# A change to a kernel

A Trainium2 kernel in raw Bass. Each change is traced through the code before it is run; then its result is given, and at the end why.

## The inputs

The reference program's inputs, by name, type and shape:

~~~text
L0_attn_x: float32 [16, 256, 128]
L0_attn_Wq: float32 [128, 128]
L0_attn_bq: float32 [128]
L0_attn_Wk: float32 [128, 128]
L0_attn_bk: float32 [128]
L0_attn_Wv: float32 [128, 128]
L0_attn_bv: float32 [128]
L0_attn_Wo: float32 [128, 128]
L0_attn_bo: float32 [128]
L0_ffn_norm1_w: float32 [128]
L0_ffn_norm2_w: float32 [128]
L0_ffn_wq: float32 [128, 128]
L0_ffn_wk: float32 [128, 128]
L0_ffn_wv: float32 [128, 128]
L0_ffn_wo: float32 [128, 128]
L0_ffn_router_w: float32 [128, 8]
L0_ffn_sh_gate: float32 [128, 256]
L0_ffn_sh_up: float32 [128, 256]
L0_ffn_sh_down: float32 [256, 128]
L0_ffn_e_gate: float32 [8, 128, 256]
L0_ffn_e_up: float32 [8, 128, 256]
L0_ffn_e_down: float32 [8, 256, 128]
L1_attn_W: float32 [400, 128]
L1_ffn_router_w: float32 [8, 128]
L1_ffn_router_b: float32 [8]
L1_ffn_experts_inter: float32 [7, 128, 512]
L1_ffn_experts_out: float32 [7, 512, 128]
~~~

## The kernel

This version passes the check below. Parts that the changes do not touch are left out, as marked.

~~~python
from contextlib import ExitStack
import concourse.bass as bass
from concourse import mybir
import numpy as np
F32 = mybir.dt.float32
F16 = mybir.dt.float16
BF16 = mybir.dt.bfloat16
I32 = mybir.dt.int32
U32 = mybir.dt.uint32
ALU = mybir.AluOpType
ACT = mybir.ActivationFunctionType
AX = mybir.AxisListType
ds = bass.ds
P = 128
NB, S, D = 16, 256, 128
NT = NB * S
NTILE = NT // P
TC = S // P
H, DH = 16, 8
NG, NJ = 4, 4
NE = 8
# ... lines 22 to 62 left out
        self.eng, self.sem, self.per, self.b, self.k = eng, sem, per, b, 0
# ... lines 64 to 107 left out
        elif k in (5, 11):
            lk(dve.tensor_reduce(m[k // 11], p2 if k == 11 else pr, AX.X, ALU.max))
        elif k in (6, 12):
            lk(dve.tensor_tensor(sc, p2 if k == 12 else pr, wide(m[k // 12]), ALU.is_equal))
        elif k in (7, 13):
            lk(dve.tensor_tensor(sc, sc, pri, ALU.mult))
        elif k in (8, 14):
            lk(dve.tensor_reduce(two, sc, AX.X, ALU.max))
        elif k in (9, 15):
# ... lines 117 to 120 left out
        elif k in (16, 18):
            lk(dve.tensor_scalar(one, m[k // 18], 0.0, None, ALU.is_gt))
        elif k in (17, 19):
# ... lines 124 to 126 left out
def semaphores(nc, ctx, held=()):
    taken = list(held)
    def clear():
        nc.clear_and_free_semaphores(taken)
        nc.all_engine_barrier()
    def take(name):
        taken.append(nc.alloc_semaphore(name))
        return taken[-1]
    ctx.callback(clear)
    return take
SOFT_STEPS = 2 * NB
SHIFT_LAST = 31
# ... lines 139 to 141 left out
SOFT_AT = {"T": -43, "QK": -37, "V": -31, "PR": 46, "MXb": 2, "OTb": 29, "MXa": -8, "YT": 43, "OTa": 22}
def soft_layers(nc, X, XB, cst, QK, Vx, weights, experts, split, arriving, w, cstb, dram):
    NU, NS, NPT = H // 2, H, 8
    NPART, LIFT_FROM = 3 * (NE + 1), 4
    STEPS = range(-3, SOFT_STEPS + 2)
    with ExitStack() as ctx:
        take = semaphores(nc, ctx, arriving.semaphores)
        def sb(name, shape, dt):
            return ctx.enter_context(nc.sbuf_tensor(f"{name}S", shape, dt))
        def pb(name, shape, dt):
            return ctx.enter_context(nc.psum_tensor(f"{name}S", shape, dt))
        def sem(name):
            return take(f"{name}S")
# ... lines 155 to 159 left out
        mv = sb("mv", [P, TC, 2], F32)
        ve = sb("ve", [P, 2, TC], F32)
        rs = sb("rs", [P, 2, TC], F32)
# ... lines 163 to 184 left out
        s_rs = sem("s_rs")
# ... lines 186 to 210 left out
        def held_before(name, t):
            ring = BANK_B if name in BANK_B else BANK_A
            place = 24 * t + SOFT_AT[name]
            held = [(24 * b + SOFT_AT[n], n, b) for n in ring for b in range(SOFT_STEPS)]
            held = [h for h in held if h[0] < place]
# ... lines 216 to 228 left out
        def _(sp):
            def shift(t, a):
                reach(sp, free["MXb" if a else "MXa"], t + 1)
                sp.dma_start(QK[SHIFT_LAST:P:32, t % 3, 2 * a:2 * a + 2, 0, :], nm[:, a, :]).then_inc(s_sh[a], 16)
# ... lines 233 to 265 left out
        def _(pool):
            pool.memset(half[:], -0.5).then_inc(s_half, 1)
            pool.wait_ge(s_half, 1)
            def normalized(t):
                kind, b = t // NB, t % NB
                pool.wait_ge(s_ve, t + 1)
                pool.tensor_tensor(rs[:, 0:kind + 1, :], ve[:, 0:kind + 1, :], half[:, 0:kind + 1, :], ALU.pow)\
                    .then_inc(s_rs, 1)
                pool.wait_ge(s_rs, t + 1)
# ... lines 275 to 283 left out
            def split_low(t):
                whole, halves = part_of(t)
                pool.wait_ge(s_high, t - LIFT_FROM + 1)
                pool.tensor_tensor(halves[1], whole, halves[0], ALU.subtract).then_inc(s_split, 1)
# ... lines 288 to 298 left out
            def late_weights(k):
# ... lines 300 to 305 left out
                elif k == 3:
                    pool.tensor_scalar(route0[:], route0[:], float(LIFT), None, ALU.mult).then_inc(s_late, 1)
# ... lines 308 to 314 left out
                elif k == 6:
                    pool.tensor_copy(cstb[:, 0:P], cst[:, C_IDENT:C_IDENT + P]).then_inc(s_late, 1)
                elif k == 7:
                    pool.tensor_copy(cstb[:, P:2 * P], cst[:, C_LATE:C_LATE + P]).then_inc(s_late, 1)
# ... lines 319 to 330 left out
        def _(act):
# ... lines 332 to 344 left out
            def high(t):
                reach(act, full["QK"], t + 1)
                ps = bank("QK").rearrange("p (a s) -> p a s", a=2)
# ... lines 348 to 360 left out
            def lift(t):
# ... lines 362 to 364 left out
                act.activation(whole, whole, ACT.Copy, scale=float(LIFT)).then_inc(s_lift, 1)
# ... lines 366 to 404 left out
        def _(dve):
            def moments(t):
# ... lines 407 to 412 left out
                for c in range(TC):
                    dve.bn_stats(stats[:, c, :], rows_of(X, b)[c]).then_inc(s_ln, 1)
                for c in range(TC):
                    dve.wait_ge(s_ln, 4 * t + c + 1)
                    dve.bn_aggr(mv[:, c, :], stats[:, c, :]).then_inc(s_ln, 1)
# ... lines 418 to 423 left out
            def low(t):
                dve.wait_ge(s_hi, t + 1)
                ps = bank("QK").rearrange("p (a s) -> p a s", a=2)
# ... lines 427 to 446 left out
            def take_out(t):
                kind, b = t // NB, t % NB
                dve.wait_ge(full["PR"], t + 1)
                ps = bank("PR")[:, 0:TC * D].rearrange("p (c d) -> p c d", c=TC)
# ... lines 451 to 454 left out
                else:
                    dve.wait_ge(s_y, t + 1)
                    xt = XB[:, b * TC:b * TC + TC, :]
                    dve.tensor_tensor(xt, xt, ps, ALU.add).then_inc(free["PR"], 1)
# ... lines 459 to 467 left out
            def largest(t, n):
# ... lines 469 to 473 left out
                dve.tensor_reduce(mxs[:, u // 4, :, at], score_ps[:, n % 2, :].rearrange("p (c s) -> p c s", c=TC),
                                  AX.X, ALU.max).then_inc(s_max, 1)
# ... lines 476 to 494 left out
        def _(pe):
# ... lines 496 to 550 left out
            def both_scores(t, u):
# ... lines 552 to 557 left out
                for k in range(2):
# ... lines 559 to 565 left out
                    for c in range(TC):
                        rows = slice(c * P, (c + 1) * P)
                        cols = slice(c * S, (c + 1) * S)
                        if has(t + 1):
                            part = slice(band, band + SHIFT_LAST)
                            scored = pe.matmul(score_ps[:, k, cols], QK[part, new, g, 0, rows], QK[part, new, g, 1, :],
                                               start=True, stop=True)
                        if has(t):
                            part = slice(other, other + 32)
# ... lines 575 to 624 left out
POWER_AT = {"T": -14, "CS": -7, "QK": -13, "V": -10, "OT0": 14, "OT2": 13, "OT1": 15, "RT": 32, "RL": 33}
MULT_BY_DVE = ()
def power_layer(nc, X, cst, cstb, QK, Vx, w, Y, chosen, router, bias, yd, wi, wo, dram):
    NU, NE, NA, NW, WD, WU = H // 2, 4, 4, 12, 4 * P, 6 * P
    EXPERTS, EARLY = 8, (NB - 2) * TC
    STEPS = range(-3, NB + 5)
    AWAKE, AGAIN = {("T", 0): 24, ("QK", 0): 3, ("V", 0): 5, ("CS", 0): 4, ("QK", 1): 3, ("V", 1): 5, "scores": 6}, 2
    with ExitStack() as ctx:
        take = semaphores(nc, ctx)
        def sb(name, shape, dt):
            return ctx.enter_context(nc.sbuf_tensor(f"{name}P", shape, dt))
        def pb(name, banks):
            return ctx.enter_context(nc.psum_tensor(f"{name}P", [P, banks, 512], F32))
        def sem(name):
            return take(f"{name}P")
# ... lines 640 to 644 left out
        mv = sb("mv", [P, TC, 2], F32)
        rs = sb("rs", [P, TC], F32)
# ... lines 647 to 659 left out
        far = sb("far", [P, H, DH + 1], F32)
# ... lines 661 to 679 left out
        s_rs = sem("s_rs")
# ... lines 681 to 717 left out
        def held_before(name, t):
# ... lines 719 to 721 left out
            held = [((NU * b + POWER_AT[n], order.index(n)), n, b) for n in ring for b in range(NB)]
            held = [h for h in held if h[0] < at]
# ... lines 724 to 749 left out
        def _(sp):
# ... lines 751 to 765 left out
            rows = yd.rearrange("(t p) d -> p t d", p=P)
            def store(t):
                sp.wait_ge(s_Y, t + 1)
                part = slice(t * TC, t * TC + TC)
                sp.dma_start(rows[:, part, 0:D], Y[:, part, :]).then_inc(s_stored, 16)
            sp.wait_ge(s_zero, 5)
            for t in STEPS:
                if t == 1:
                    sp.dma_start(wi[:], dram["L1_ffn_experts_inter"].rearrange("e d f -> d e f")).then_inc(s_w, 16)
# ... lines 775 to 786 left out
        def _(pool):
# ... lines 788 to 795 left out
            def normalized(t, c):
                if c == 0:
                    pool.wait_ge(s_rs, 2 * t + 2)
                    reach(pool, full["T"], t)
                pool.tensor_scalar(y[:, c, :], batch_rows(t)[c], mv[:, c, 0:1], rs[:, c:c + 1],
                                   ALU.subtract, ALU.mult).then_inc(s_y, 1)
            def normalized_out(t, c):
# ... lines 803 to 805 left out
                pool.tensor_scalar(tmp[:, c, :], yn[:, c, :], pmv[:, c, 0:1], prs[:, c:c + 1],
                                   ALU.subtract, ALU.mult).then_inc(s_tmp, 1)
# ... lines 808 to 829 left out
        def _(act):
# ... lines 831 to 854 left out
            def in_root(t):
                act.wait_ge(s_ln, 4 * t + 4)
                reach(act, s_y, 2 * t)
                act.activation(lv[:, 0, :], mv[:, :, 1], ACT.Ln, bias=eps[:, 1:2]).then_inc(s_rs, 1)
                act.wait_ge(s_rs, 2 * t + 1)
                act.activation(rs[:], lv[:, 0, :], ACT.Exp, scale=-0.5).then_inc(s_rs, 1)
# ... lines 861 to 887 left out
            def odds():
                act.wait_ge(s_choose, chosen.SHIFTED)
                part = chosen.pr[:, 0:EARLY, :]
                act.activation(part, part, ACT.Exp).then_inc(s_odds, 1)
# ... lines 892 to 931 left out
        def _(dve):
            def moments(t):
# ... lines 934 to 936 left out
                for c in range(TC):
                    dve.wait_ge(s_ln, 4 * t + c + 1)
                    dve.bn_aggr(mv[:, c, :], stats[:, c, :]).then_inc(s_ln, 1)
            def low(t):
                dve.wait_ge(s_hi, t + 1)
                dve.tensor_tensor(HL[:, t % 3, 1:4:2, :], bank("QK").rearrange("p (a s) -> p a s", a=2),
                                  HL[:, t % 3, 0:3:2, :], ALU.subtract).then_inc(free["QK"], 1)
            def log_gates(t):
# ... lines 945 to 947 left out
                dve.scalar_tensor_tensor(lg[:], x, 0.0, ge[:], ALU.min, ALU.subtract).then_inc(free["V"], 1)
            def decay_rows(t):
                dve.wait_ge(s_part, t + 1)
                reach(dve, s_m, 96 * t)
                dve.tensor_tensor(rest[:], bank("CS")[0:H, 0:S], parts[:, 0, :], ALU.subtract).then_inc(free["CS"], 1)
# ... lines 953 to 955 left out
                dve.tensor_tensor(parts[:, 2, :], rest[:], parts[:, 1, :], ALU.subtract).then_inc(s_rest, 1)
# ... lines 957 to 986 left out
            def normalize_late(t):
                dve.wait_ge(full["OT1"], t + 1)
                dve.wait_ge(free["OT2"], t + 1)
                dve.tensor_tensor(far[:], turned("OT1")[:, :, 0:DH + 1], far[:], ALU.add).then_inc(free["OT1"], 1)
# ... lines 991 to 1069 left out
        def _(pe):
# ... lines 1071 to 1111 left out
            late = cstb[:, P:2 * P].unsqueeze(1).to_broadcast([P, 4, P])
# ... lines 1113 to 1125 left out
            def near_blocks(n):
# ... lines 1127 to 1131 left out
                for k in range(2):
                    g = 2 * (u // NJ) + k
                    for c in range(TC):
                        rows = slice(c * P, (c + 1) * P)
# ... lines 1136 to 1144 left out
            def score_rows(u):
                band = 32 * ((u + 1) % NJ)
                return slice(band, band + SHIFT_LAST)
# ... lines 1148 to 1171 left out
            for t in STEPS:
                for u in range(NU):
# ... lines 1174 to 1179 left out
                    for name, place in POWER_AT.items():
# ... lines 1181 to 1190 left out
                        elif name == "QK":
                            project(b)
                        elif name == "V":
                            values(b)
                        elif name == "CS":
                            cumulate(b)
                        elif name == "RT":
                            route_turn(b)
                        elif name == "RL":
# ... lines 1200 to 1210 left out
class Arriving:
    CHUNKS = (0, 2, 8, 16, 24, NTILE)
    def __init__(self, nc, sb):
# ... lines 1214 to 1216 left out
        self.s_x = [nc.alloc_semaphore(f"s_x{k}") for k in range(len(self.CHUNKS) - 1)]
        self.s_flat = nc.alloc_semaphore("s_flat")
        self.semaphores = self.s_x + [self.s_flat]
    def wait_for_tokens(self, eng, tile):
        if tile in self.CHUNKS:
            eng.wait_ge(self.s_x[self.CHUNKS.index(tile)], 16)
def load_weights(nc, cst, arriving, X, QK, Vx, w, weights, dram):
    with ExitStack() as ctx:
        take = semaphores(nc, ctx)
        def sem(name):
            return take(name)
        names = ["wq0", "wk0", "wv0", "wo0", "wq2", "wk2", "wv2"]
        rows = ctx.enter_context(nc.sbuf_tensor("rows", [P, len(names), D], F32))
# ... lines 1230 to 1245 left out
        def _(sp):
            for k, src in enumerate([dram["L0_attn_Wq"], dram["L0_attn_Wk"], dram["L0_attn_Wv"], dram["L0_attn_Wo"]]):
                sp.dma_start(rows[:, k, :], src).then_inc(s_rows, 16)
            xt = dram["L0_attn_x"].rearrange("b (c p) d -> p (b c) d", p=P)
            for k, (at, to) in enumerate(zip(arriving.CHUNKS, arriving.CHUNKS[1:])):
                sp.dma_start(X[:, at:to, :], xt[:, at:to, :]).then_inc(arriving.s_x[k], 16)
                if k == 0:
                    sp.dma_start(rows[:, 4:7, :], dram["L1_attn_W"][0:3 * D, :].rearrange("(a p) d -> p a d", a=3))\
# ... lines 1254 to 1256 left out
            sp.dma_start(weights[1]["wo"][:], dram["L0_ffn_wo"]).then_inc(arriving.s_flat, 16)
# ... lines 1258 to 1282 left out
        def _(pe):
            pe.wait_ge(s_rows, 128)
            for k in range(len(names)):
                pe.transpose(turned[:, k, 0:P], rows[:, k, :], cst[:, 0:P]).then_inc(s_turned, 1)
            pe.transpose(turned[:, 7, 0:H + NE], gates[:], cst[0:H + NE, 0:H + NE]).then_inc(s_turned, 1)
            pe.wait_ge(s_spread, 1)
            pe.matmul(turned[:, 0, 0:D], spread_v[:], weights[0]["wo"][:], start=True, stop=False)
# ... lines 1290 to 1294 left out
        def _(dve):
            for k, name in enumerate(("wq", "wk", "wv", "wo")):
# ... lines 1297 to 1308 left out
            dve.wait_ge(s_turned, 8)
            dve.tensor_copy(weights[2]["wv"][:, 0:D], turned[:, 6, 0:P])
            dve.tensor_copy(weights[2]["wv"][:, D:D + H].rearrange("p (j a k) -> p a j k", j=NJ, a=2),
                            turned[:, 7, 0:H].rearrange("p (a j k) -> p a j k", j=NJ, a=2))
            dve.tensor_copy(w["router1"][:], turned[:, 7, H:H + NE])
            dve.wait_ge(s_out, 1)
# ... lines 1315 to 1321 stand in the diff
        def sb(name, shape, dt=F32):
            return ctx.enter_context(nc.sbuf_tensor(f"t{name}1", shape, dt))
        def sem(name):
            return take(f"t{name}1")
        c8 = [P, T, NE]
        sc, sel, m, one, two, mask = chosen.sc, chosen.sel, chosen.m, chosen.one, chosen.two, chosen.mask
        s_v = sem("s_v")
# ... lines 1329 to 1333 left out
        s_clear = sem("s_clear")
# ... lines 1335 to 1345 left out
        whole = sb("whole", [P, 2 * T], I32)
        part = sb("part", [P, 2, 2 * T], I32)
        place = sb("place", [P, 2, 2 * T])
        in_row = sb("in_row", [P, 2 * T, P], BF16)
        in_tile = sb("in_tile", [P, 2 * T, NSLOT], BF16)
        found = sb("found", [P, 2 * T, 2, NSLOT], BF16)
        who = sb("who", [P, 2, NSLOT])
        empty = sb("empty", [P, NSLOT])
        late = sb("late", [P, NSLOT])
        number = sb("number", [P, NSLOT])
        to = sb("to", [P, 2, NSLOT])
        ok = sb("ok", [P, T])
        ps = ctx.enter_context(nc.psum_tensor("tps", [P, 4, 512], F32))
        block = ctx.enter_context(nc.Block())
        def wide(ap):
            return ap.unsqueeze(2).to_broadcast(c8)
        def row(at):
            return cst[:, at:at + NE].unsqueeze(1).to_broadcast(c8)
        marks = {}
        @block.vector
        def _(dve):
            lk = Link(dve, s_v, 0, 0)
            for k in range(chosen.COUNT):
                if k == chosen.SHIFTED:
                    marks["pr"] = lk.k
                    dve.wait_ge(s_a, 1)
                chosen.step(dve, lk, cst, LATE, k)
            marks["mask"] = lk.k
            dve.wait_ge(s_p, 2)
            dve.wait_ge(s_zero, 4)
            lk(dve.tensor_copy(totals[:], ps[:, 1, 0:T * NE].rearrange("p (t e) -> p e t", e=NE)))
            for e in range(NE):
                lk(dve.tensor_tensor_scan(prefix[:, e, :], totals[:, e, :], zeros[:], 0.0, ALU.add, ALU.add))
            lk(dve.tensor_tensor(prefix[:], prefix[:], totals[:], ALU.subtract))
            lk(dve.tensor_tensor(ranks[:], ps[:, 0, 0:T * NE].rearrange("p (t e) -> p t e", e=NE),
                                 prefix[:].rearrange("p e t -> p t e"), ALU.add))
            for c in range(2):
                lk(dve.tensor_tensor(sc[:], sel[:, c, :, :], ranks[:], ALU.mult))
                lk(dve.tensor_reduce(one[:], sc[:], AX.X, ALU.add))
                lk(dve.tensor_tensor(sc[:], sel[:, c, :, :], row(C_BASE), ALU.mult))
                lk(dve.tensor_reduce(two[:], sc[:], AX.X, ALU.add))
                lk(dve.scalar_tensor_tensor(slot[:, c, :], one[:], -1.0, two[:], ALU.add, ALU.add))
                lk(dve.tensor_scalar(ok[:], one[:], float(CAP), None, ALU.is_le))
                lk(dve.scalar_tensor_tensor(ok[:], one[:], 1.0, ok[:], ALU.is_ge, ALU.mult))
                lk(dve.scalar_tensor_tensor(ok[:], two[:], float(CAP * (NE - 1)), ok[:], ALU.is_lt, ALU.mult))
                lk(dve.tensor_tensor(weight[:, :, c], ok[:], m[:, c, :], ALU.mult))
                lk(dve.tensor_scalar(ok[:], ok[:], -float(BEYOND), float(BEYOND), ALU.mult, ALU.add))
                lk(dve.scalar_tensor_tensor(slot[:, c, :], slot[:, c, :], 0.0, ok[:], ALU.max, ALU.add))
            marks["weight"] = lk.k
            lk(dve.tensor_copy(whole[:], slot[:].rearrange("p c t -> p (c t)")))
            lk(dve.tensor_scalar(part[:, 0, :], whole[:], 7, None, ALU.logical_shift_right),
               dve.tensor_scalar(part[:, 1, :], whole[:], P - 1, None, ALU.bitwise_and))
            lk(dve.tensor_copy(place[:], part[:]))
            lk(dve.tensor_scalar(away[:], place[:, 1, 0:BY_ACT], -1.0, None, ALU.mult))
            marks["away"] = lk.k
            lk(dve.tensor_tensor(in_tile[:], cst[:, C_Q:C_Q + NSLOT].unsqueeze(1).to_broadcast([P, 2 * T, NSLOT]),
                                 place[:, 0, :].unsqueeze(2).to_broadcast([P, 2 * T, NSLOT]), ALU.is_equal))
            lk(dve.tensor_tensor(found[:, :, 0, :], in_tile[:],
                                 cst[:, C_Q + 1:C_Q + 1 + 2 * T].unsqueeze(2).to_broadcast([P, 2 * T, NSLOT]),
                                 ALU.mult),
               dve.tensor_scalar(found[:, :, 1, :], in_tile[:], cst[:, C_P:C_P + 1], None, ALU.mult))
            for n in range(8):
                for t in range(max(n * T // 4, BY_ACT), (n + 1) * T // 4):
                    lk.also(dve.tensor_scalar(in_row[:, t, :], q16[:], place[:, 1, t:t + 1], None, ALU.is_equal))
                marks["in_row", n] = lk.k
            lk(dve.tensor_tensor(one[:], sel[:, 0, :, NE - 1], m[:, 0, :], ALU.mult))
            lk(dve.tensor_tensor(two[:], sel[:, 1, :, NE - 1], m[:, 1, :], ALU.mult))
            lk(dve.tensor_tensor(noop[:], one[:], two[:], ALU.add))
            dve.wait_ge(s_p, 3)
            lk(dve.tensor_copy(who[:].rearrange("p a n -> p (a n)"), ps[:, 3, 0:2 * NSLOT]))
            lk(dve.tensor_scalar(empty[:], who[:, 0, :], 0.0, float(BEYOND), ALU.is_equal, ALU.mult),
               dve.tensor_scalar(late[:], who[:, 0, :], T + 0.5, -float(NT), ALU.is_gt, ALU.mult),
               dve.tensor_scalar(pick[:, :, 0], who[:, 0, :], T + 0.5, None, ALU.is_lt),
               dve.tensor_scalar(pick[:, :, 1], who[:, 0, :], T + 0.5, None, ALU.is_gt),
               dve.scalar_tensor_tensor(number[:], who[:, 0, :], float(P), who[:, 1, :], ALU.mult, ALU.add))
# ... lines 1421 to 1426 stand in the diff
            pool.memset(zeros[:], 0.0).then_inc(s_zero, 1)
            pool.tensor_copy(tri[:], cst[:, C_TRI:C_TRI + 2 * P]).then_inc(s_zero, 1)
# ... lines 1429 to 1434 stand in the diff
            act.activation(chosen.pr[:, LATE, :], chosen.pr[:, LATE, :], ACT.Exp).then_inc(s_a, 1)
            act.wait_ge(s_v, marks["away"])
            for t in range(BY_ACT):
                if t >= 2:
                    act.wait_ge(s_row, t - 1)
                act.activation(off[:, t % 2, :], cst[:, C_Q:C_Q + P], ACT.Abs, bias=away[:, t:t + 1]).then_inc(s_off, 1)
# ... lines 1441 to 1443 left out
        def _(sp):
            sp.wait_ge(s_zero, 1)
            span = od.rearrange("(k p r) d -> k p (r d)", p=P, r=1024 // D)
            for k in range(span.shape[0]):
                sp.dma_start(span[k], zero[:]).then_inc(s_clear, 16)
            sp.wait_ge(s_v, marks["weight"])
            sp.dma_start(yd.rearrange("(t p) d -> p t d", p=P)[:, :, D:D + 2], weight[:]).then_inc(s_clear, 16)
            sp.wait_ge(s_clear, 16 * (span.shape[0] + 1))
        @block.tensor
        def _(pe):
            pe.wait_ge(s_v, marks["mask"])
            pe.wait_ge(s_zero, 3)
            flat = mask[:].rearrange("p t e -> p (t e)")
            pe.matmul(ps[:, 0, 0:T * NE], tri[:, 0:P], flat, start=True, stop=True).then_inc(s_p, 1)
            pe.matmul(ps[:, 1, 0:T * NE], tri[:, P:2 * P], flat, start=True, stop=True)\
              .then_inc(s_p, 1)
            for t in range(2 * T):
                if t % (T // 4) == 0:
                    pe.wait_ge(s_v, marks["in_row", t // (T // 4)])
                if t < BY_ACT:
                    pe.wait_ge(s_row, t + 1)
                last = pe.matmul(ps[:, 3, 0:2 * NSLOT], in_row[:, t, :],
# ... lines 1466 to 1468 left out
CAP = NT // NE
NSLOT = CAP * (NE - 1) // P
BEYOND = 1 << 20
def gated_layer(nc, X, XB, cst, cstb, split, norm, router):
    NBLK, TB, EX, FC = 8, 4, NE + 1, F0 // P
# ... lines 1474 to 1476 left out
    STEPS = range(-1, NBLK + 1)
    with ExitStack() as ctx:
        take = semaphores(nc, ctx)
        def sb(name, shape, dt=F32):
            return ctx.enter_context(nc.sbuf_tensor(f"g{name}", shape, dt))
        def sem(name):
            return take(f"g{name}")
# ... lines 1484 to 1510 left out
        mv = sb("mv", [P, TB, 2])
        ve = sb("ve", [P, TB])
        rs = sb("rs", [P, TB])
# ... lines 1514 to 1540 left out
        s_rs = sem("s_rs")
# ... lines 1542 to 1544 left out
        def has(t):
            return 0 <= t < NBLK
# ... lines 1547 to 1552 left out
        def _(pool):
# ... lines 1554 to 1559 left out
            def out_root(t):
                pool.wait_ge(s_ve, t + 1)
                reach(pool, s_res, t)
                pool.tensor_tensor(rs[:], ve[:], half[:], ALU.pow).then_inc(s_rs, 1)
            def low(n):
                e, c = unit(n)
                pool.wait_ge(s_high, n + 1)
                pool.tensor_tensor(hid[:, n // FC % NHID, 1, c, :], prod[:, n % NPROD, :], hid[:, n // FC % NHID, 0, c, :],
                                   ALU.subtract).then_inc(s_hid, 1)
            for t in STEPS:
                for q in range(NQ):
                    n = t * NQ + q
                    if 0 <= n - 1 < NBLK * NQ:
# ... lines 1573 to 1578 left out
        def _(pe):
            ident = cst[:, C_IDENT:C_IDENT + P]
            late = cstb[:, P:2 * P].unsqueeze(1).to_broadcast([P, 4, P])
            def keep_awake(count):
                for _ in range(count):
                    pe.matmul(gate_ps[:, 0, :], cstb[:, 0:P], late, start=True, stop=True)
# ... lines 1585 to 1638 left out
        def _(act):
            def scaled(t):
                act.wait_ge(s_irs, t + 1)
                reach(act, s_turn, t)
                for c in range(TB):
                    last = act.activation(y[:, c, :], XB[:, t * TB + c, :], ACT.Copy, scale=irs[:, c:c + 1])
# ... lines 1645 to 1664 left out
            for t in STEPS:
                for q in range(NQ):
                    n = t * NQ + q
                    if 0 <= n < NBLK * NQ:
                        gate(n)
                    if 0 <= n - 1 < NBLK * NQ:
# ... lines 1671 to 1684 left out
        def _(dve):
            def wide(ap):
                return ap.unsqueeze(2).to_broadcast(c8)
            def in_moments(t):
                lk = Link(dve, s_in, 2 * TB + 1, t)
                reach(dve, s_irs, t)
                lk(*[dve.bn_stats(istats[:, c, :], XB[:, t * TB + c, :]) for c in range(TB)])
# ... lines 1692 to 1694 left out
            def in_low(t):
                dve.wait_ge(s_hi, t + 1)
                dve.scalar_tensor_tensor(hT[:, t % 2, 1, :], turn_ps[:], norm[:, 0:1], hT[:, t % 2, 0, :],
                                         ALU.mult, ALU.subtract).then_inc(s_lo, 1)
            def route(t, part):
                pri = cst[:, C_PRI:C_PRI + NE].unsqueeze(1).to_broadcast(c8)
                lk = Link(dve, s_route, ROUTE, t)
                if part == 0:
# ... lines 1703 to 1705 left out
                    lk(dve.tensor_reduce(m[:, 0, :], lg[:], AX.X, ALU.max))
                    lk(dve.tensor_tensor(pr[:], lg[:], wide(m[:, 0, :]), ALU.subtract))
                    lk(dve.tensor_scalar(sc[:], pr[:], 0.0, None, ALU.is_equal))
                elif part == 1:
                    lk.skip_to(4)
                    lk(dve.tensor_tensor(sc[:], sc[:], pri, ALU.mult))
                    lk(dve.tensor_reduce(two[:], sc[:], AX.X, ALU.max))
# ... lines 1713 to 1716 left out
                    lk(dve.tensor_reduce(m[:, 1, :], p2[:], AX.X, ALU.max))
                elif part == 2:
# ... lines 1719 to 1721 left out
                    lk(dve.tensor_reduce(two[:], sc[:], AX.X, ALU.max))
                    lk(dve.tensor_tensor(sel[:, 1, :, :], sc[:], wide(two[:]), ALU.is_equal))
                elif part == 3:
# ... lines 1725 to 1730 left out
                    lk(dve.tensor_reduce(total[:], odds[:], AX.X, ALU.add))
                elif part == 4:
                    lk.skip_to(18)
                    lk(dve.tensor_reduce(one[:], sc[:], AX.X, ALU.add))
# ... lines 1735 to 1752 left out
            def add(x):
# ... lines 1754 to 1758 left out
                for t in range(TB):
                    d = down_ps[:, x % 2, t * D:(t + 1) * D]
                    before = acc[:, (x - 1) % 3, t, :] if which else XB[:, b * TB + t, :]
# ... lines 1762 to 1764 left out
            def norm_moments(t):
# ... lines 1766 to 1769 left out
                lk(*[dve.bn_aggr(mv[:, c, :], stats[:, c, :]) for c in range(TB)])
                dve.tensor_scalar(ve[:], mv[:, :, 1], EPS_LN, None, ALU.add).then_inc(s_ve, 1)
            def norm_apply(t):
                a = acc[:, (EX - 1) % 3, :, :]
                lk = Link(dve, s_l, 3 * TB, t).skip_to(2 * TB)
                dve.wait_ge(s_rs, t + 1)
                lk(*[dve.tensor_scalar(tmp[:, c, :], a[:, c, :], mv[:, c, 0:1], rs[:, c:c + 1],
                                       ALU.subtract, ALU.mult) for c in range(TB)])
                xt = X[:, t * TB:t * TB + TB, :]
                dve.tensor_tensor(xt, xt, tmp[:], ALU.add).then_inc(s_res, 1)
            for t in STEPS:
                for q in range(NQ):
                    n = t * NQ + q
                    if 0 <= n < NBLK * NQ:
                        product(n)
                    if 1 <= q < 5 and t == 0:
                        route(t, q)
                    if q == 6 and t == 0:
                        route(t, 5)
                    if n % FC == 0 and 0 <= n // FC - 3 < NBLK * EX:
# ... lines 1790 to 1796 left out
                    if q == 10 and has(t + 1):
                        in_low(t + 1)
                    if q == 13 and has(t + 1):
                        route(t + 1, 0)
                    if 13 < q < 18 and has(t + 1) and t + 1 > 0:
                        route(t + 1, q - 13)
# ... lines 1803 to 1813 stand in the diff
            return take(f"c{name}")
        xT = sb("xT", [P, 2, CAP])
        hid = sb("hid", [P, 2, FC, CAP])
        res = sb("res", [P, 2, TB, D])
        got = sb("got", [P, 2, NTILE, D])
        stats = sb("stats", [P, NTILE, 6])
        mv = sb("mv", [P, NTILE, 2])
        rs = sb("rs", [P, NTILE])
        nm = sb("nm", [P, NTILE])
        two = sb("two", [P, TB, 2])
        slot_w = sb("slot_w", [P, 2, TB])
        lv = sb("lv", [P, TB])
        eps = sb("eps", [P, 1])
# ... lines 1827 to 1833 stand in the diff
        s_hid = sem("s_hid")
        s_op = sem("s_op")
        s_res = sem("s_res")
        s_sent = [sem(f"s_sent{k}") for k in range(2)]
        s_got = [sem(f"s_got{k}") for k in range(NBLK)]
        s_pass = sem("s_pass")
        s_two = sem("s_two")
        s_sum = sem("s_sum")
        s_rs = sem("s_rs")
# ... lines 1843 to 1848 stand in the diff
        @block.sync
        def _(sp):
            sp.wait_ge(s_sent[0], 16 * TB * 4)
            sp.wait_ge(s_sent[1], 16 * TB * 3)
            rows = od.rearrange("(c t p) d -> c p t d", c=2, p=P)
            for n in range(NBLK):
                for c in range(2):
                    sp.dma_start(got[:, c, n * TB:(n + 1) * TB, :], rows[c, :, n * TB:(n + 1) * TB, :])\
# ... lines 1857 to 1863 stand in the diff
        def _(pool):
            pool.memset(eps[:], EPS_LN).then_inc(s_ready, 1)
            def gather(e):
                if e >= 3:
                    pool.wait_ge(s_turn, e - 2)
                    pool.wait_ge(s_two, 2 * (e - 3) + 1)
                for c in range(TB):
                    t = e * TB + c
                    pool.indirect_dma_start(xe[:, e % 3, c, :], None, yd,
                                            bass.IndirectOffsetOnAxis(ap=idx_in[:, t:t + 1], axis=0),
                                            bounds_check=NT - 1, oob_is_err=False).then_inc(s_xe[e % 3], 16)
            def scatter(e):
                pool.wait_ge(s_res, e + 1)
                for c in range(TB):
                    t = e * TB + c
                    pool.indirect_dma_start(od, bass.IndirectOffsetOnAxis(ap=idx_out[:, t:t + 1], axis=0),
                                            res[:, e % 2, c, :], None, bounds_check=2 * NT - 1, oob_is_err=False)\
# ... lines 1881 to 1896 stand in the diff
            ident = cst[:, C_IDENT:C_IDENT + P]
            def turn(e):
                pe.wait_ge(s_xe[e % 3], 16 * TB * (e // 3 + 1))
                if e >= 2:
                    pe.wait_ge(s_xT, e - 1)
                for c in range(TB):
                    last = pe.transpose(turn_ps[:, e % 2, c * P:(c + 1) * P], xe[:, e % 3, c, 0:D], ident)
                last.then_inc(s_turn, 1)
            def up(e):
                pe.wait_ge(s_xT, e + 1)
                for c in range(FC):
                    if e >= 1:
                        pe.wait_ge(s_hid, FC * (e - 1) + c + 1)
                    pe.matmul(hid_ps[:, c, :], wi[:, e, c * P:(c + 1) * P], xT[:, e % 2, :], start=True, stop=True)\
                      .then_inc(s_hp, 1)
            def down(e):
# ... lines 1913 to 1915 left out
                for t in range(TB):
                    for c in range(FC):
                        last = pe.matmul(out_ps[:, e % 2, t * D:(t + 1) * D], hid[:, e % 2, c, t * P:(t + 1) * P],
                                         wo[:, e, c, :], start=(c == 0), stop=(c == FC - 1))
                last.then_inc(s_op, 1)
            for _ in range(24):
                pe.matmul(hid_ps[:, 0, :], cstb[:, 0:P], cstb[:, P:2 * P].unsqueeze(1).to_broadcast([P, 4, P]),
# ... lines 1923 to 1931 left out
            def passed(n):
# ... lines 1933 to 1936 left out
                part = Y[:, TB * n:TB * n + TB, :].rearrange("p t d -> p (t d)")
                pe.matmul(ps[:, n, :], ident, part, start=True, stop=False)
            def gathered(n):
                pe.wait_ge(s_got[n], 32)
                for c in range(2):
                    part = got[:, c, TB * n:TB * n + TB, :].rearrange("p t d -> p (t d)")
                    last = pe.matmul(ps[:, n, :], ident, part, start=False, stop=(c == 1))
                last.then_inc(s_sum, 1)
            pe.wait_ge(s_xT, NX)
            pe.wait_ge(s_pass, NTILE)
            for n in range(NBLK):
                if n == NBLK // 2:
                    pe.wait_ge(s_sent[0], 16 * TB * 4)
                passed(n)
            for n in range(NBLK):
                gathered(n)
        @block.scalar
        def _(act):
# ... lines 1955 to 1964 left out
            def root(n):
                part = slice(TB * n, TB * n + TB)
                act.wait_ge(s_n, 2 * TB * (n + 1))
                if n >= 1:
                    act.wait_ge(s_rs, 2 * n)
                act.activation(lv[:], mv[:, part, 1], ACT.Ln, bias=eps[:, 0:1]).then_inc(s_rs, 1)
                act.wait_ge(s_rs, 2 * n + 1)
# ... lines 1972 to 1978 stand in the diff
                last.then_inc(s_f, 1)
            act.wait_ge(s_ready, 1)
            for n in range(NBLK):
                root(n)
                if n >= 1:
                    apply(n - 1)
            apply(NBLK - 1)
        @block.vector
        def _(dve):
            def slot_weights(e):
                dve.wait_ge(s_xe[e % 3], 16 * TB * (e // 3 + 1))
                if e >= 1:
                    dve.wait_ge(s_two, 2 * e)
                dve.tensor_tensor(two[:], xe[:, e % 3, :, D:D + 2], pick[:, TB * e:TB * e + TB, :], ALU.mult)\
                   .then_inc(s_two, 1)
                dve.wait_ge(s_two, 2 * e + 1)
                dve.tensor_reduce(slot_w[:, e % 2, :], two[:], AX.X, ALU.add).then_inc(s_two, 1)
# ... lines 1996 to 2004 left out
            def pass_through(e):
                for t in range(5 * e, min(NTILE, 5 * e + 5)):
                    dve.tensor_scalar(Y[:, t, :], Y[:, t, :], noop[:, t:t + 1], None, ALU.mult).then_inc(s_pass, 1)
# ... lines 2008 to 2010 left out
                    slot_weights(e + 1)
                scale(e)
                pass_through(e)
            def shift(n):
                dve.wait_ge(s_rs, 2 * n + 2)
# ... lines 2016 to 2021 stand in the diff
                    dve.bn_stats(stats[:, TB * n + t, :], ps[:, n, t * D:(t + 1) * D]).then_inc(s_n, 1)
                for t in range(TB * n, TB * n + TB):
                    dve.wait_ge(s_n, TB * n + t + 1)
# ... lines 2025 to 2031 stand in the diff
            return ctx.enter_context(nc.sbuf_tensor(name, shape, dt))
        X = sb("X", [P, NTILE, D], F32)
        XB = sb("XB", [P, NTILE, D], F32)
        cst = sb("cst", [P, C_ALL], F32)
        cstb = sb("cstb", [P, 2 * P], BF16)
# ... lines 2037 to 2039 left out
        for n in range(3):
            a = {"wq": sb(f"wq_{n}", [P, D], F32), "wk": sb(f"wk_{n}", [P, D], F32),
                 "wv": sb(f"wv_{n}", [P, D + (H if n == 2 else 0)], F32)}
            if n < 2:
                a["wo"] = sb(f"wo_{n}", [P, D], F32)
# ... lines 2045 to 2049 left out
        QK = sb("QK", [P, 3, NG, 2, S], F16)
        with ExitStack() as c1:
            split = c1.enter_context(nc.sbuf_tensor("split", [P, 3, 2, (NE + 1) * F0], F16))
            with ExitStack() as c2:
                arriving = Arriving(nc, lambda name, shape, dt: c2.enter_context(nc.sbuf_tensor(name, shape, dt)))
                load_weights(nc, cst, arriving, X, QK, Vx, w, weights, dram)
                experts = c2.enter_context(nc.sbuf_tensor("experts", [P, 3, NE + 1, F0], F32))
                soft_layers(nc, X, XB, cst, QK, Vx, weights, experts, split, arriving, w, cstb, dram)
            gated_layer(nc, X, XB, cst, cstb, split, w["norm2"], w["router0"])
        chosen = Choice(sb)
        xe = sb("xe", [P, 3, CAP // P, D + 2], F32)
        yd = nc.dram_tensor("tokens", [NT, D + 2], F32).ap()
        od = nc.dram_tensor("expert_outputs", [2 * NT, D], F32).ap()
        wi = sb("wi", [P, NE - 1, F1], F32)
        wo = sb("wo", [P, NE - 1, F1 // P, D], F32)
        power_layer(nc, X, cst, cstb, QK, Vx, weights[2], XB, chosen, w["router1"], w["bias1"], yd, wi, wo, dram)
        idx_in = sb("idx_in", [P, NSLOT], U32)
# ... lines 2067 to 2074 stand in the diff
    from concourse import mybir as _mybir
    from concourse.bass_utils import run_bass_kernel_spmd as _run
    nc = _bacc.Bacc("TRN2", target_bir_lowering=False, num_devices=1)
    arrays, dram = {}, {}
    for name, a in list(inputs.items()) + [("constants", constant_table())]:
        a = _np.ascontiguousarray(a)
# ... lines 2081 to 2086 left out
~~~

## The check

Each version is built for the chip and then run in the instruction-level simulator with its race detector on. The run must end, and the outputs must be finite and agree with the reference within bounds. A version can fail by a data race, a semaphore race, a deadlock, NaN or inf, wrong values, a read of memory that it has not written, or a refusal by the build. The simulator fills memory that was never written with NaN and refuses most reads of bytes that still belong to an earlier tile.

## Change 1, to the kernel above

~~~diff
--- before.py
+++ after.py
@@ -1315,7 +1315,7 @@
             dve.tensor_copy(weights[0]["bo"][:], turned[:, 0, 0:D])
             dve.wait_ge(s_out, 2)
             dve.tensor_copy(w["bias1"][:], turned[:, 1, 0:NE])
-def route(nc, cst, chosen, idx_in, idx_out, pick, noop, xe, yd, od):
+def route(nc, cst, chosen, idx_in, idx_out, pick, noop, xe, s_xe0, yd, od):
     T, LATE, BY_ACT = NTILE, slice(NTILE - 2 * TC, NTILE), 14
     with ExitStack() as ctx:
         take = semaphores(nc, ctx)
@@ -1421,6 +1421,7 @@
             lk(dve.scalar_tensor_tensor(to[:, 0, :], number[:], -float(P), empty[:], ALU.add, ALU.add))
             lk(dve.tensor_tensor(to[:, 1, :], to[:, 0, :], late[:], ALU.add))
             lk(dve.tensor_copy(idx_out[:], to[:, 0, :]), dve.tensor_copy(idx_in[:], to[:, 1, :]))
+            marks["index"] = lk.k
         @block.gpsimd
         def _(pool):
             pool.memset(zero[:], 0.0).then_inc(s_zero, 1)
@@ -1429,6 +1430,11 @@
             pool.tensor_copy(q16[:], cst[:, C_Q:C_Q + P]).then_inc(s_zero, 1)
             pool.memset(xe[:], 0.0).then_inc(s_zero, 1)
             pool.wait_ge(s_zero, 5)
+            pool.wait_ge(s_clear, 16 * (2 * NT * D // (P * 1024) + 1))
+            pool.wait_ge(s_v, marks["index"])
+            for t in range(CAP // P):
+                pool.indirect_dma_start(xe[:, 0, t, :], None, yd, bass.IndirectOffsetOnAxis(ap=idx_in[:, t:t + 1], axis=0),
+                                        bounds_check=NT - 1, oob_is_err=False).then_inc(s_xe0, 16)
         @block.scalar
         def _(act):
             act.wait_ge(s_v, marks["pr"])
@@ -1803,11 +1809,11 @@
                     if q == 2 and has(t) and t > 0:
                         route(t, 5)
             dve.wait_ge(s_res, NBLK)
-def capped_mixture(nc, idx_in, idx_out, pick, noop, xe, Y, X, cst, cstb, wi, wo, out, yd, od):
+def capped_mixture(nc, idx_in, idx_out, pick, noop, xe, s_xe0, Y, X, cst, cstb, wi, wo, out, yd, od):
     NX, TB, FC = NE - 1, CAP // P, F1 // P
-    NBLK = NTILE // TB
+    NBLK, BY_DVE = NTILE // TB, 2
     with ExitStack() as ctx:
-        take = semaphores(nc, ctx)
+        take = semaphores(nc, ctx, held=[s_xe0])
         def sb(name, shape, dt=F32):
             return ctx.enter_context(nc.sbuf_tensor(f"c{name}", shape, dt))
         def sem(name):
@@ -1827,7 +1833,7 @@
         ps = ctx.enter_context(nc.psum_tensor("cps", [P, 8, 512], F32))
         turn_ps, hid_ps, out_ps = ps[:, 0:2, :], ps[:, 2:6, :], ps[:, 6:8, :]
         s_ready = sem("s_ready")
-        s_xe = [sem(f"s_xe{k}") for k in range(3)]
+        s_xe = [s_xe0] + [sem(f"s_xe{k}") for k in (1, 2)]
         s_turn = sem("s_turn")
         s_xT = sem("s_xT")
         s_hp = sem("s_hp")
@@ -1843,6 +1849,8 @@
         s_x = sem("s_x")
         s_nm = sem("s_nm")
         s_f = sem("s_f")
+        s_g = sem("s_g")
+        s_last = sem("s_last")
         s_n = sem("s_n")
         s_out = sem("s_out")
         block = ctx.enter_context(nc.Block())
@@ -1857,7 +1865,10 @@
                       .then_inc(s_got[n], 16)
             ot = out.rearrange("b (c p) d -> p (b c) d", p=P)
             for n in range(NBLK):
-                sp.wait_ge(s_x, n + 1)
+                if n == NBLK - 1:
+                    sp.wait_ge(s_last, 1)
+                else:
+                    sp.wait_ge(s_x, n + 1)
                 sp.dma_start(ot[:, TB * n:TB * n + TB, :], X[:, TB * n:TB * n + TB, :]).then_inc(s_out, 16)
             sp.wait_ge(s_out, 16 * NBLK)
         @block.gpsimd
@@ -1881,16 +1892,16 @@
                         .then_inc(s_sent[e % 2], 16)
             def residual(n):
                 pool.wait_ge(s_f, n + 1)
+                pool.wait_ge(s_g, n + 1)
                 part = slice(TB * n, TB * n + TB)
                 pool.tensor_tensor(X[:, part, :], X[:, part, :], Y[:, part, :], ALU.add).then_inc(s_x, 1)
-            gather(0)
             gather(1)
             gather(2)
             for e in range(NX):
                 if e + 3 < NX:
                     gather(e + 3)
                 scatter(e)
-            for n in range(NBLK):
+            for n in range(NBLK - 1):
                 residual(n)
         @block.tensor
         def _(pe):
@@ -1972,7 +1983,7 @@
                 act.activation(rs[:, part], lv[:], ACT.Exp, scale=-0.5).then_inc(s_rs, 1)
             def apply(n):
                 act.wait_ge(s_nm, n + 1)
-                for t in range(TB):
+                for t in range(TB - BY_DVE):
                     a = TB * n + t
                     last = act.activation(Y[:, a, :], ps[:, n, t * D:(t + 1) * D], ACT.Identity, bias=nm[:, a:a + 1],
                                           scale=rs[:, a:a + 1])
@@ -2016,6 +2027,12 @@
                 part = slice(TB * n, TB * n + TB)
                 dve.scalar_tensor_tensor(nm[:, part], mv[:, part, 0], -1.0, rs[:, part], ALU.mult, ALU.mult)\
                    .then_inc(s_nm, 1)
+            def apply(n):
+                for t in range(TB - BY_DVE, TB):
+                    a = TB * n + t
+                    last = dve.tensor_scalar(Y[:, a, :], ps[:, n, t * D:(t + 1) * D], mv[:, a, 0:1], rs[:, a:a + 1],
+                                             ALU.subtract, ALU.mult)
+                last.then_inc(s_g, 1)
             for n in range(NBLK):
                 dve.wait_ge(s_sum, n + 1)
                 for t in range(TB):
@@ -2025,7 +2042,13 @@
                     dve.bn_aggr(mv[:, t, :], stats[:, t, :]).then_inc(s_n, 1)
                 if n >= 1:
                     shift(n - 1)
+                    apply(n - 1)
             shift(NBLK - 1)
+            apply(NBLK - 1)
+            dve.wait_ge(s_f, NBLK)
+            dve.wait_ge(s_g, NBLK)
+            part = slice(NTILE - TB, NTILE)
+            dve.tensor_tensor(X[:, part, :], X[:, part, :], Y[:, part, :], ALU.add).then_inc(s_last, 1)
 def build(nc, dram, out):
     with ExitStack() as ctx:
         def sb(name, shape, dt):
@@ -2067,8 +2090,9 @@
         idx_out = sb("idx_out", [P, NSLOT], U32)
         pick = sb("pick", [P, NSLOT, 2], F32)
         noop = sb("noop", [P, NTILE], F32)
-        route(nc, cst, chosen, idx_in, idx_out, pick, noop, xe, yd, od)
-        capped_mixture(nc, idx_in, idx_out, pick, noop, xe, XB, X, cst, cstb, wi, wo, out, yd, od)
+        s_xe0 = nc.alloc_semaphore("s_xe0")
+        route(nc, cst, chosen, idx_in, idx_out, pick, noop, xe, s_xe0, yd, od)
+        capped_mixture(nc, idx_in, idx_out, pick, noop, xe, s_xe0, XB, X, cst, cstb, wi, wo, out, yd, od)
 def kernel(**inputs):
     import numpy as _np
     import concourse.bacc as _bacc
~~~

### Trace

1. Hunks in order.
 - `route` gains `s_xe0`. `marks["index"]` is set after the `idx_out`/`idx_in` copies.
 - Pool in `route` waits on `s_clear` and `s_v`, then issues four indirect gathers into `xe[:, 0, t, :]` on `s_xe0`.
 - `capped_mixture` takes `s_xe0` as held, adds `BY_DVE = 2`, and builds `s_xe` from `s_xe0` plus two new semaphores. It adds `s_g` and `s_last`.
 - SP waits on `s_last` for the last block.
 - Pool's `residual` also waits on `s_g`. `gather(0)` is removed, and the residual loop stops at `NBLK - 1`.
 - ACT `apply` covers `range(TB - BY_DVE)`.
 - DVE gains its own `apply` reading `ps[:, n, ...]`, plus the final add into X.
 - `build` allocates `s_xe0` and passes it on.

2. Constants. NT = 4096, P = 128, NTILE = 32, CAP = 512, TB = 4, NBLK = 8, NX = 7, NSLOT = 28. `od` has 8192 rows, so `span.shape[0]` is 8192/1024 = 8. The pool target is 16 * (1048576 // 131072 + 1) = 144. SP issues eight zeroing DMAs and one weight DMA, 9 * 16 = 144, which is the total of all increments. At 144 every one of them has landed, the weight columns `yd[:, D:D+2]` included.

3. Can the new waits in `route` deadlock? SP needs `s_zero` 1 and `marks["weight"]`. DVE needs `s_zero` 4, `s_p` and `s_a`. Pool produces all five `s_zero` increments before its new waits, and nothing printed after them on Pool feeds another engine. Those waits end.

4. Is `marks["index"]` defined when Pool's body runs? The vector body precedes the gpsimd body, as it does for the other marks. The mark is taken after the copies to `idx_out` and `idx_in`. `Link`'s body is left out, but the same use serves `marks["weight"]`, whose DMA reads the last-written weight buffer. Both index copies precede the mark, `idx_in` last.

5. Gather against the memset of `xe`: `pool.memset(xe[:], 0.0).then_inc(s_zero, 1)` is the fifth increment, and `pool.wait_ge(s_zero, 5)` stands before the gather. The write order is held. Columns 0:D of `yd` come from the preceding layer's stores on `s_stored`. Their final wait is in left-out lines, and that layer's `clear` with its barrier lies between in either version.

6. Suppose the gathers were still in flight when `route` ends. They touch `xe`, `idx_in` and `yd`, all owned by `build`, so nothing freed by `route` is hit. `s_xe0` is not in `route`'s `taken` list; it is cleared through `held=[s_xe0]` at the end of `capped_mixture`. The name does not meet `cs_xe1` or `cs_xe2`.

7. Count on `s_xe[0]`. Four DMAs at 16 give 64. `turn(0)` and `slot_weights(0)` wait for 16 * 4 * 1 = 64. `gather(3)` first waits `s_turn` 1 and `s_two` 1, then raises it to 128; `turn(3)` waits for 128. `gather(6)` waits `s_turn` 4 and `s_two` 7, then raises it to 192. Each further set of increments follows both earlier readers.

8. DVE `apply(n)` operands. `rs` of block n: `shift(n)` waits `s_rs` 2n + 2. `mv`: root(n) on ACT waited `s_n` 8(n + 1), so `bn_aggr` has completed before `rs` exists. `mv[:, a, 0:1]` and `rs[:, a:a+1]` are both F32, there is one PSUM tensor input, and the output is SBUF. This is legal.

9. Y overwritten while PE reads it? `passed(n)` reads Y; `gathered(n)` follows and its last matmul increments `s_sum`. DVE waited `s_sum` n + 1 before the stats. The Trainium skill's TensorE page has matmuls complete in program order, so those Y reads are finished.

10. Loops. Block 0: iteration n = 1 does stats of bank 1, then `shift(0)` waiting `s_rs` 2, then `apply(0)` on tiles 2 and 3. ACT `apply(0)` runs after root(1) on tiles 0 and 1. Middle: `shift(3)` waits 8, given by root(3). Last: `shift(7)` waits 16, given by root(7), which needs `s_n` 64; all 64 precede it. There is no cycle.

11. Final add. DVE waits `s_f` 8 and `s_g` 8, then writes X tiles 28 to 31 and increments `s_last`. Pool handles blocks 0 to 6, so `s_x` reaches 7. SP asks for `s_x` 1 to 7, then `s_last` 1. Each X block has one writer, and each store follows it. Both halves of Y are covered by the two waits.

12. PSUM bank sharing between the two `apply` functions. Does anything keep ACT and DVE off bank n at once? ACT: `act.wait_ge(s_nm, n + 1)` then reads `ps[:, n, 0:128]` and `ps[:, n, 128:256]`. DVE: `shift(n)` increments `s_nm`, then at once reads `ps[:, n, 256:384]` and `ps[:, n, 384:512]`. `ps` is `[P, 8, 512]` F32, so index n is one 2 KiB bank, and all 128 partitions put both engines in all four quadrants.

13. Orders to test for that pair. ACT's `apply(n)` increments only `s_f`, which DVE waits on only after `apply(7)`. DVE's `apply(n)` increments `s_g`, which ACT never waits on. For block 7, ACT waits `s_nm` 8, the very increment issued right before DVE's `apply(7)`: both start together. For block 0, ACT reaches `apply(0)` after root(1), while DVE may still be in `apply(0)`. No line separates them. The earlier version had ACT alone read bank n after the statistics, DVE being on bank n + 1.

14. The bytes are disjoint and both accesses are reads, so this is no ordinary value race. The Trainium skill's PSUM page nevertheless counts a ScalarE read beside a VectorE read of one bank and quadrant as a collision, disjoint columns included, with wrong data for the readers. The check names a PSUM bank conflict among its data races. Whether its detector fires on two reads is not shown.

15. Weighing. The early gather, counts, index mark, Y hazards and final store all close by named waits. The one unordered pair is ACT `apply(n)` against DVE `apply(n)` on bank n, met in every block and nearly certain in block 7. The forecast is a PSUM bank conflict, with real doubt because a byte-level detector would accept two reads.

Verdict before the run: it fails with a data race (chance of passing: 46 in 100).

### Result

The version failed with a data race.

~~~text
PsumBankConflict: PSUM bank conflict (core 0): Activation READ(cps) and the earlier DVE READ(cps) both use PSUM bank 0, partitions 0-31, and nothing orders them: the earlier instruction is DVE instruction #2689 and engine Activation is only synchronized with DVE instructions through #2687.
Prior Instruction I-26702 : DVE TensorScalarPtr out=[dt.float32@XB_set+384:[[4096, 128], [1, 128]]] in=[dt.float32@cps_set+384:[[4096, 128], [1, 128]], dt.float32@cmv_set+6:[[64, 128], [1, 1]], dt.float32@crs_set+3:[[32, 128], [1, 1]]] op0=AluOpType.subtract reverse0=False op1=AluOpType.mult reverse1=False apply_transpose=False is_tensor_scalar_addr=False is_scalar_tensor_tensor=False is_tensor_tensor_scan=False negate_second_output=False  update:S[cs_g]++1
Current Instruction I-26505 : ACT Activation wait:S[cs_nm]>=1 out=[dt.float32@XB_set:[[4096, 128], [1, 128]]] in=[dt.float32@cps_set:[[4096, 128], [1, 128]], dt.float32@cnm_set:[[32, 128], [1, 1]], dt.float32@crs_set:[[32, 128], [1, 1]], 0] func=ActivationFunctionType.Identity 
~~~

## Trying a fix

Steps 12 and 13 found it: DVE #2689 is `apply(0)` on tile 3 (`cps_set+384`, `cs_g`), while Activation's tile 0 read of bank 0 waits only for `cs_nm` 1, hence synchronization only through #2687. ACT must also wait for `s_g`; DVE needs no counterpart.

~~~diff
--- before.py
+++ after.py
@@ -1984,4 +1984,5 @@
             def apply(n):
                 act.wait_ge(s_nm, n + 1)
+                act.wait_ge(s_g, n + 1)
                 for t in range(TB - BY_DVE):
                     a = TB * n + t
~~~

`s_g` reaches n + 1 on the last DVE read of bank n, so both ACT reads come after it; later DVE work uses other banks. DVE's `apply(n)` needs only `root(n)`, which ACT issues before its own `apply(n)`, so no cycle arises. One increment per block matches the count. The remaining risk is a fault hidden behind this one, perhaps in the early gather, though its printed waits close. Chance of passing: 90 in 100.

The patched version passed the check.

The run confirms that the wait on `s_g` clears the reported conflict and that no deadlock follows; the patched version was not run on a chip. The patch cures the fault. It gives up the overlap of the two halves of a block; a DVE wait on `s_f` would also do. "needs only `root(n)`" is false: before block 7, DVE first takes the next block's statistics, behind `s_sum` n + 2.

## Why change 1 failed

The PSUM page of the Trainium skill decides: two engines in one bank and quadrant need an order, two reads included. Before the change ACT alone applied a block, and `s_nm` put DVE's statistics of that bank before it.

A run on a chip would be harmed where the reads overlap: that page measured ScalarE-read with VectorE-read colliding, disjoint columns included, with wrong data. This kernel was not run on one.

The trace in hindsight. The forecast was right. Steps 12 and 13 decided it: same bank, and no wait in either direction.

Step 13 is false in "DVE being on bank n + 1". In the earlier version the loop takes the statistics of block n + 1 before `shift(n)`, so after `s_nm` n + 1 DVE moves to bank n + 2, where there is one. Its "both start together" for block 7 is not assured either: ACT runs `apply(6)` between `root(7)` and `apply(7)`, while DVE's `shift(7)` waits on ACT only for `root(7)`.

Step 3 is false in "nothing printed after them on Pool feeds another engine". The gathers after the waits raise `s_xe0`, which `turn(0)` and `slot_weights(0)` await at 64; the absence of deadlock still stands, and the patched version's run ended.

Step 14 is false in "The check names a PSUM bank conflict among its data races": the printed check lists a data race but no bank conflict. The result settles step 14's doubt: the detector does fire on two reads, and the conflict counts as a data race. It reported block 0, before the block 7 that step 15 called nearly certain.

Step 4 is false in "last-written": before `marks["weight"]` the writes of `ok` and `slot` follow the last write of `weight`; its conclusion stands. Steps 4 and 5 leaned on left-out lines, `Link`'s body and the final `s_stored` wait. The patched version showed no second fault.

To carry over. When two different engines among TensorE, ScalarE and VectorE access one PSUM bank in the same 32-partition quadrant, look for an order between their accesses, by a wait or a chain of waits, even when both only read and their columns are disjoint.
